# GpSimd gather loop of the edge phase: a one-column scratch write after each chunk, with its own buffer and semaphore

A Trainium2 kernel in raw Bass, reviewed for correctness before it was run.

## The reference

~~~python
import numpy as np
import jax
import jax.numpy as jnp
def _softmax(x, axis=-1):
    return jax.nn.softmax(x, axis=axis)
def _gelu(x):
    return jax.nn.gelu(x, approximate=True)
def _silu(x):
    return jax.nn.silu(x)
def _sigmoid(x):
    return jax.nn.sigmoid(x)
def _layernorm(x, axis=-1, eps=1e-05):
    m = jnp.mean(x, axis=axis, keepdims=True)
    v = jnp.var(x, axis=axis, keepdims=True)
    return (x - m) / jnp.sqrt(v + eps)
def _scatter_add(tgt, idx, src, axis=0):
    return tgt.at[idx].add(src)
def _segment_sum(src, seg, n):
    return jax.ops.segment_sum(src, seg, n)
kernel_name = 'mk_gps_d1_gnn_r16_6e3821'
def setup_inputs(seed: int=0):
    np.random.seed(seed)
    _w = jnp.asarray
    def _rec_inputs():
        import jax
        import jax.numpy as jnp
        _gk = jax.random.key(seed)
        x = -0.000202 + 1 * jax.random.normal(jax.random.fold_in(_gk, 1), (6250, 256), jnp.float32)
        _s = jax.random.randint(jax.random.fold_in(_gk, 2), (50000,), 0, 6250, jnp.int32)
        _d = jax.random.randint(jax.random.fold_in(_gk, 3), (50000,), 0, 6250, jnp.int32)
        _loop = jnp.arange(6250, dtype=jnp.int32)
        src = jnp.concatenate([_s, _d, _loop])
        dst = jnp.concatenate([_d, _s, _loop])
        _o = jnp.argsort(dst, stable=True)
        src = src[_o]
        dst = dst[_o]
        edge_attr_64 = 0.000283511 + 1.00007 * jax.random.normal(jax.random.fold_in(_gk, 11), (106250, 64), jnp.float32)
        return (x, src, dst, edge_attr_64)
    x, src, dst, edge_attr_64 = _rec_inputs()
    def _L0_gnn_setup():
        import jax, jax.numpy as jnp
        import numpy as np
        N_NODES = 25000
        N_EDGES = 18750
        D_NODE = 256
        D_EDGE = 64
        LN_EPS = 0.001
        key = jax.random.key(seed)
        k1, k2, k3, k4 = jax.random.split(key, 4)
        node_features = jax.random.normal(k1, (N_NODES, D_NODE), dtype=jnp.float32)
        edge_index = jax.random.randint(k2, (2, N_EDGES), 0, N_NODES, dtype=jnp.int32)
        edge_features = jax.random.normal(k3, (N_EDGES, D_EDGE), dtype=jnp.float32)
        W = jax.random.normal(k4, (D_NODE + D_EDGE, D_NODE), dtype=jnp.float32) * (1.0 / np.sqrt(D_NODE + D_EDGE))
        b = jnp.zeros((D_NODE,), dtype=jnp.float32)
        gamma = jnp.ones((D_NODE,), dtype=jnp.float32)
        beta = jnp.zeros((D_NODE,), dtype=jnp.float32)
        return {'node_features': node_features, 'edge_index': edge_index, 'edge_features': edge_features, 'W': W, 'b': b, 'gamma': gamma, 'beta': beta}
    _L0_gnn_all = _L0_gnn_setup()
    _L0_gnn_in = {k: v for k, v in _L0_gnn_all.items() if k in ('W', 'b', 'gamma', 'beta')}
    del _L0_gnn_all
    def _L0_mix_setup():
        import jax, jax.numpy as jnp
        import numpy as np
        HEADS = 8
        DIM_HEAD = 64
        EPS = 1e-05
        def _inst_norm_lastdim(t):
            mu = jnp.mean(t, axis=-1, keepdims=True)
            var = jnp.mean(jnp.square(t - mu), axis=-1, keepdims=True)
            return (t - mu) * jax.lax.rsqrt(var + EPS)
        key = jax.random.key(seed)
        k1, k2, k3, k4 = jax.random.split(key, 4)
        b, n, dim = (4, 512, 256)
        inner = HEADS * DIM_HEAD
        x = jax.random.normal(k1, (b, n, dim), dtype=jnp.float32)
        Wqkv = jax.random.normal(k2, (3 * inner, dim), dtype=jnp.float32) * (1.0 / np.sqrt(dim))
        Wout = jax.random.normal(k3, (dim, inner), dtype=jnp.float32) * (1.0 / np.sqrt(inner))
        bout = jax.random.normal(k4, (dim,), dtype=jnp.float32) * 0.01
        return {'x': x, 'Wqkv': Wqkv, 'Wout': Wout, 'bout': bout}
    _L0_mix_all = _L0_mix_setup()
    _L0_mix_in = {k: v for k, v in _L0_mix_all.items() if k in ('Wqkv', 'Wout', 'bout')}
    del _L0_mix_all
    def _L0_ffn_setup():
        import jax, jax.numpy as jnp
        import numpy as np
        B, K, D = (512, 16, 256)
        E = 32
        H = int(D * 0.25)
        key = jax.random.key(seed)
        ks = jax.random.split(key, 7)
        d_rs = D ** (-0.5)
        h_rs = H ** (-0.5)
        x = jax.random.normal(ks[0], (B, K, D), dtype=jnp.float32)
        router_w = jax.random.uniform(ks[1], (E, D), jnp.float32, -d_rs, d_rs)
        router_b = jax.random.uniform(ks[2], (E,), jnp.float32, -d_rs, d_rs)
        W1 = jax.random.uniform(ks[3], (E, D, H), jnp.float32, -h_rs, h_rs)
        b1 = jax.random.uniform(ks[4], (E, H), jnp.float32, -h_rs, h_rs)
        W2 = jax.random.uniform(ks[5], (E, H, D), jnp.float32, -d_rs, d_rs)
        b2 = jax.random.uniform(ks[6], (E, D), jnp.float32, -d_rs, d_rs)
        return {'x': x, 'router_w': router_w, 'router_b': router_b, 'W1': W1, 'b1': b1, 'W2': W2, 'b2': b2}
    _L0_ffn_all = _L0_ffn_setup()
    _L0_ffn_in = {k: v for k, v in _L0_ffn_all.items() if k in ('router_w', 'router_b', 'W1', 'b1', 'W2', 'b2')}
    del _L0_ffn_all
    return {'x': x, 'src': src, 'dst': dst, 'edge_attr_64': edge_attr_64, 'L0_gnn_W': _L0_gnn_in['W'], 'L0_gnn_b': _L0_gnn_in['b'], 'L0_gnn_gamma': _L0_gnn_in['gamma'], 'L0_gnn_beta': _L0_gnn_in['beta'], 'L0_mix_Wqkv': _L0_mix_in['Wqkv'], 'L0_mix_Wout': _L0_mix_in['Wout'], 'L0_mix_bout': _L0_mix_in['bout'], 'L0_ffn_router_w': _L0_ffn_in['router_w'], 'L0_ffn_router_b': _L0_ffn_in['router_b'], 'L0_ffn_W1': _L0_ffn_in['W1'], 'L0_ffn_b1': _L0_ffn_in['b1'], 'L0_ffn_W2': _L0_ffn_in['W2'], 'L0_ffn_b2': _L0_ffn_in['b2']}
def reference(x, src, dst, edge_attr_64, L0_gnn_W, L0_gnn_b, L0_gnn_gamma, L0_gnn_beta, L0_mix_Wqkv, L0_mix_Wout, L0_mix_bout, L0_ffn_router_w, L0_ffn_router_b, L0_ffn_W1, L0_ffn_b1, L0_ffn_W2, L0_ffn_b2):
    import jax
    import jax.numpy as jnp
    def _L0_gnn_ref(node_features, edge_index, edge_features, W, b, gamma, beta):
        import jax, jax.numpy as jnp
        import numpy as np
        N_NODES = 25000
        N_EDGES = 18750
        D_NODE = 256
        D_EDGE = 64
        LN_EPS = 0.001
        source = edge_index[0]
        target = edge_index[1]
        msgs = jnp.concatenate([node_features[source], edge_features], axis=-1)
        msgs = jax.nn.silu(msgs @ W + b)
        out = jax.ops.segment_sum(msgs, target, num_segments=node_features.shape[0])
        mean = jnp.mean(out, axis=-1, keepdims=True)
        var = jnp.mean(jnp.square(out - mean), axis=-1, keepdims=True)
        out = (out - mean) * jax.lax.rsqrt(var + LN_EPS) * gamma + beta
        return out
    def _L0_mix_ref(x, Wqkv, Wout, bout):
        import jax, jax.numpy as jnp
        import numpy as np
        HEADS = 8
        DIM_HEAD = 64
        EPS = 1e-05
        def _inst_norm_lastdim(t):
            mu = jnp.mean(t, axis=-1, keepdims=True)
            var = jnp.mean(jnp.square(t - mu), axis=-1, keepdims=True)
            return (t - mu) * jax.lax.rsqrt(var + EPS)
        b, n, dim = x.shape
        qkv = jnp.einsum('bnc,fc->bnf', x, Wqkv)
        q, k, v = jnp.split(qkv, 3, axis=-1)
        def to_heads(t):
            return t.reshape(b, n, HEADS, DIM_HEAD).transpose(0, 2, 1, 3)
        q, k, v = (to_heads(q), to_heads(k), to_heads(v))
        k = _inst_norm_lastdim(k)
        v = _inst_norm_lastdim(v)
        dots = jnp.einsum('bhnd,bhne->bhde', k, v)
        out = jnp.einsum('bhnd,bhde->bhne', q, dots) / n
        out = out.transpose(0, 2, 1, 3).reshape(b, n, HEADS * DIM_HEAD)
        return jnp.einsum('bnf,cf->bnc', out, Wout) + bout
    def _L0_ffn_ref(x, router_w, router_b, W1, b1, W2, b2):
        import jax, jax.numpy as jnp
        import numpy as np
        B, K, D = (512, 16, 256)
        E = 32
        H = int(D * 0.25)
        xf = x.reshape(-1, D)
        logits = xf @ router_w.T + router_b
        idx = jnp.argmax(logits, axis=-1)
        w1t = jnp.take(W1, idx, axis=0)
        h = jnp.einsum('nd,ndh->nh', xf, w1t) + jnp.take(b1, idx, axis=0)
        h = jax.nn.relu(h)
        w2t = jnp.take(W2, idx, axis=0)
        out = jnp.einsum('nh,nhd->nd', h, w2t) + jnp.take(b2, idx, axis=0)
        out = jax.nn.relu(out)
        return out.reshape(x.shape)
    edge_index = jnp.stack([src, dst])
    xn = _layernorm(x, axis=-1)
    x = x + _L0_gnn_ref(xn, edge_index, edge_attr_64, L0_gnn_W, L0_gnn_b, L0_gnn_gamma, L0_gnn_beta) + _L0_mix_ref(xn[None], L0_mix_Wqkv, L0_mix_Wout, L0_mix_bout)[0]
    x = x + _L0_ffn_ref(_layernorm(x, axis=-1)[None], L0_ffn_router_w, L0_ffn_router_b, L0_ffn_W1, L0_ffn_b1, L0_ffn_W2, L0_ffn_b2)[0]
    return x
_drawn_inputs = setup_inputs
def setup_inputs(seed=0):
    import zlib
    import numpy as np
    out = dict(_drawn_inputs(seed))
    spreads = {'L0_gnn_b': (0.0, 0.1), 'L0_gnn_gamma': (1.0, 0.2), 'L0_gnn_beta': (0.0, 0.1)}
    factors = {'L0_mix_bout': 5.808, 'L0_ffn_b1': 8.0, 'L0_ffn_b2': 3.477}
    for name, (base, spread) in spreads.items():
        noise = np.random.default_rng([zlib.crc32(name.encode()), seed]).standard_normal(out[name].shape)
        drawn = base * np.exp(spread * noise) if base else spread * noise
        out[name] = jnp.asarray(drawn.astype(out[name].dtype))
    for name, factor in factors.items():
        out[name] = (out[name] * factor).astype(out[name].dtype)
    return out
~~~

## The kernel before

This version passed the check below.

Parts that the change does not touch are left out, as marked.

~~~python
from contextlib import ExitStack
import numpy as np
import concourse.bass as bass
from concourse import mybir
ALU = mybir.AluOpType
ACT = mybir.ActivationFunctionType
AX = mybir.AxisListType
F32 = mybir.dt.float32
F32R = mybir.dt.float32r
I32 = mybir.dt.int32
P = 128
N_NODES = 6250
D = 256
KC = D // P
N_EDGES = 106250
D_EDGE = 64
NT = -(-N_NODES // P)
X_LOADS = [(0, 2), (2, 7)] + [(t, t + 7) for t in range(7, NT, 7)]
assert X_LOADS[-1][1] == NT
STORE = 4
STORES = -(-NT // STORE)
XT_PARTS, Y_PARTS = 3, 3
WINDOW = 32
GROUPS = P // WINDOW
QUADS = 3
PAIR = GROUPS // 2
TILES = GROUPS * QUADS
GROUP_EDGES = QUADS * P
SUPER_EDGES = GROUPS * GROUP_EDGES
NS = 2 * -(-N_EDGES // (2 * SUPER_EDGES))
NI = NS // 2
LAST_GROUPS = -(-(N_EDGES - (NS - 1) * SUPER_EDGES) // GROUP_EDGES)
assert 0 < LAST_GROUPS <= GROUPS
NC = NS * QUADS
RING_CHUNKS = 10
RAW_CHUNKS = 5
RAW = RAW_CHUNKS * GROUPS
RAW_GROUP = 8
A_TILES = NT + RAW
RAW_LOADS = [(t, min(t + RAW_GROUP, A_TILES)) for t in range(NT, A_TILES, RAW_GROUP)]
A_LOADS = X_LOADS + RAW_LOADS
RAW_STATS = 40
SS_LAG = 2
KV = 3
KV_UNITS = 2 * NT
KV_AT = 4
CB = 3
CN = NT // CB
C_LAST = NT - CB * (CN - 1)
C_FIRST = NI - CN
STEPS = 2 * QUADS
HEADS = 8
DH = 64
INNER = HEADS * DH
PAIRS = INNER // P
EXPERTS = 32
HID = 64
MEAN, RSTD, NODE = D, D + 1, D + 2
ROW = D + 4
PACK = KC * HID + D + 1
PICK = KC * HID + D
SLOT_TILES = (NT * P + EXPERTS * (P - 1)) // P
PAD_DST = 1 << 20
NO_NODE = 1 << 20
LN_EPS = 1e-5
GNN_EPS = 1e-3
HEAD_EPS = LN_EPS
def program(nc, x, attr, src, dst, base_group, base_row, w_gnn, b_gnn, gamma, beta, wq, wk_t, wv_t,
            wout_t, bout, router_t, router_b, experts, out):
    with ExitStack() as ctx:
        def sb(name, shape, dt=F32):
            return ctx.enter_context(nc.sbuf_tensor(name, shape, dt))
        def sem(name):
            return ctx.enter_context(nc.semaphore(name))
        y_dram = nc.dram_tensor("y_dram", [NT * P, D], F32).ap()
        xt_dram = nc.dram_tensor("xt_dram", [NT, P, D], F32).ap()
        sorted_in = nc.dram_tensor("sorted_in", [SLOT_TILES * P, ROW], F32).ap()
# ... lines 78 to 81 left out
        banks = ctx.enter_context(nc.psum_tensor("banks", [P, 8, 512], F32))
# ... lines 83 to 139 left out
        N_CONSTS = 9
# ... lines 141 to 237 left out
        S = Semaphores()
# ... lines 239 to 242 left out
        EMPTIED = 5
        EMPTIES = SLOT_TILES // EMPTIED
        assert SLOT_TILES == EMPTIED * EMPTIES
        packs = acc.rearrange("p t d -> p (t d)")[:, 0:EXPERTS * PICK].rearrange("p (e n) -> p e n", n=PICK)
        AT_ONCE = 8
        PACK_LOADS = 3 * (EXPERTS // AT_ONCE)
        BLOCKS = P // EXPERTS
# ... lines 250 to 466 left out
            dve.wait_ge(S.step_made, k * 2 + 1)
            dve.tensor_tensor(c_buf.step[:, :], c_buf.step[:, :], c_buf.old[:, :], ALU.subtract).then_inc(S.step_made, 1)
            dve.wait_ge(S.step_made, k * 2 + 2)
            if later(k):
                dve.wait_ge(S.offsets_summed, k)
            for c, value in enumerate((c_buf.pages[:, 0:1], c_buf.step[:, :], c_buf.old[:, :])):
                ins = dve.tensor_scalar(c_buf.spread[:, c, :], ident[0:EXPERTS, 0:EXPERTS], value, None, ALU.mult)
            ins.then_inc(S.spread_made, 1)
            dve.scalar_tensor_tensor(out=c_buf.grown[:, :], in0=c_buf.new[:, :], scalar=0.0, in1=c_buf.step[:, :], op0=ALU.is_gt, op1=ALU.mult)
            dve.scalar_tensor_tensor(out=c_buf.owner_work[:, :], in0=c_buf.page_iota[:, :], scalar=c_buf.bases[:, 1:2], in1=owner[:, :],
                                     op0=ALU.is_ge, op1=ALU.subtract)
            dve.wait_ge(S.spread_made, k + 1)
            dve.tensor_copy(c_buf.pages[:, :], c_buf.pages_after[:, 0:1].to_broadcast([EXPERTS, 2])).then_inc(S.paged, 1)
            dve.wait_ge(S.paged, k * 2 + 1)
            dve.tensor_tensor(c_buf.old[:, :], c_buf.old[:, :], c_buf.grown[:, :], ALU.add)
            dve.scalar_tensor_tensor(out=owner[:, :], in0=c_buf.page_iota[:, :], scalar=c_buf.bases[:, 0:1], in1=c_buf.owner_work[:, :],
                                     op0=ALU.is_ge, op1=ALU.subtract).then_inc(S.paged, 1)
            dve.wait_ge(S.paged, k * 2 + 2)
        def c_slots(dve, n, k, m=CB):
            def link(ins, i):
                ins.then_inc(S.slot_steps, 1)
                dve.wait_ge(S.slot_steps, k * 5 + i)
            wide = [P, m, EXPERTS]
            work, ranks = c_buf.work[:, 0:m, :], c_buf.ranks[:, 0:m, :]
            dve.wait_ge(S.offsets_summed, k + 1)
            dve.tensor_scalar(c_buf.offsets[:, :, :], offsets_region.rearrange("p (c e) -> p c e", c=3), float(P), None, ALU.mult).then_inc(S.offsets_read, 1)
            dve.wait_ge(S.offsets_read, k + 1)
            dve.wait_ge(S.ranks_read, k + 1)
            link(dve.tensor_tensor(work, ranks, c_buf.offsets[:, 0:1, :].to_broadcast(wide), ALU.is_ge), 1)
            link(dve.tensor_tensor(work, work, c_buf.offsets[:, 1:2, :].to_broadcast(wide), ALU.mult), 2)
            link(dve.tensor_tensor(work, work, c_buf.offsets[:, 2:3, :].to_broadcast(wide), ALU.add), 3)
            link(dve.tensor_tensor(work, work, ranks, ALU.add), 4)
            dve.tensor_tensor(work, work, onehot[:, bass.ds(n * CB, m), :], ALU.mult).then_inc(S.slot_steps, 1)
            dve.wait_ge(S.slot_steps, k * 5 + 5)
            dve.tensor_reduce(c_buf.slot_f[:, 0:m], work, AX.X, ALU.add).then_inc(S.slots_made, 1)
            dve.wait_ge(S.slots_made, k * 2 + 1)
            dve.tensor_copy(slot_i[:, bass.ds(n * CB, m)], c_buf.slot_f[:, 0:m]).then_inc(S.slots_made, 1)
        CLEARS = 4
        def c_clear(dve, done):
            dve.memset(owner[:, :], 0.0).then_inc(done, 1)
            dve.memset(c_buf.pages[:, :], 0.0).then_inc(done, 1)
            dve.memset(c_buf.old[:, :], 0.0).then_inc(done, 1)
            dve.tensor_scalar(c_buf.counted[:, :], reversed_iota[:, :], 0.0, None, ALU.mult).then_inc(done, 1)
        def c_pe(pe, n, k, m=CB):
            pe.wait_ge(S.offsets_read, k)
            c_mix(pe, n, k, list(part_of(1, m)) + [0, 1], m)
            c_turn(pe, k, m)
            c_logits(pe, k, m)
            c_count(pe, n, k, m)
            c_after(pe, k)
            c_bases(pe, k)
            c_spread(pe, k)
        def c_act(act, k, m=CB):
            c_root(act, k, 0, m)
            c_root(act, k, 1, m)
            for part in range(2):
                c_copy(act, k, part, m)
        def c_dve(dve, n, k, m=CB):
            c_rows_bias(dve, k, m)
            c_moments(dve, n, k, 0, m)
            c_centre(dve, n, k, m)
            c_sum(dve, n, k, m)
            c_moments(dve, n, k, 1, m)
            c_norm(dve, n, k, m)
            c_choose(dve, n, k, m)
            c_pages(dve, k)
            c_ranks(dve, n, k, m)
            c_offsets(dve, k)
            c_slots(dve, n, k, m)
        with ExitStack() as ctx_b:
            def sb_b(name, shape, dt=F32):
                return ctx_b.enter_context(nc.sbuf_tensor(name, shape, dt))
            w_edge = sb_b("w_edge", [P, D])
            attr_sb = sb_b("attr_sb", [P, 2, QUADS, PAIR, P])
            msg = sb_b("msg", [P, RING_CHUNKS, GROUPS, D])
            ring = msg.rearrange("p c g d -> p (c g d)")
            Y_RING, XN_RING, XT_RING = 12, 4, 12
            WARM_UP = 8
            assert RAW_CHUNKS * GROUPS + Y_RING <= RING_CHUNKS * GROUPS
            y = ring[:, RAW * D:(RAW + Y_RING) * D].rearrange("p (t d) -> p t d", d=D)
            xn = node_work[:, 0:XN_RING, :]
            xt = node_work[:, XN_RING:XN_RING + XT_RING, :]
            mask = sb_b("mask", [P, 2, TILES, WINDOW])
            place_mask = sb_b("place_mask", [P, 2, 2 * P])
            window = sb_b("window", [P, 2, D])
            w_node = place_mask
            b_rows = window[:, 0, :]
            mask_space = mask.rearrange("p h t w -> p (h t w)")
            stats = mask_space[:, 0:A_TILES * 6].rearrange("p (t f) -> p t f", f=6)
            moments = mask_space[:, A_TILES * 6:A_TILES * 8].rearrange("p (t f) -> p t f", f=2)
            rstd = mask_space[:, A_TILES * 8:A_TILES * 9]
            shift = mask_space[:, A_TILES * 9:A_TILES * 10]
            RAW_AT = NT + 1 - RAW
            raw_landed = [sem(f"raw_landed{i}") for i in range(len(RAW_LOADS))]
            def stats_at(i, t):
                lo, hi = A_LOADS[i]
                return max(0, lo - 8 + (t - lo) // 2) if t < NT else RAW_STATS + (t - NT) // 2
            def average_at(i):
                lo, hi = A_LOADS[i]
                return max(0, lo - 5) if lo < NT else stats_at(i, hi - 1)
            def scale_at(i):
                lo, hi = A_LOADS[i]
                return lo - 3 if lo < NT else average_at(i) + 2
            def x_of(t):
                return x_all[:, t, :] if t < NT else acc[:, RAW_AT + t - NT, :]
            def gathers_of(n):
                if n < RAW_CHUNKS:
                    return 0
                return GROUPS if n < NC - QUADS else LAST_GROUPS
            head_var = sb_b("head_var", [P, 2 * HEADS])
            kv_scale = sb_b("kv_scale", [P, HEADS])
            wkv_mean = sb_b("wkv_mean", [P, KC * 2 * HEADS])
            b_steps = sem("b_steps")
            w_edge_landed = sem("w_edge_landed")
            attr_landed = [sem(f"attr_landed{h}") for h in range(2)]
            kv_xt_landed = [sem(f"kv_xt_landed{r}") for r in range(KV)]
            gathered = [sem(f"gathered{c}") for c in range(RING_CHUNKS)]
            edge_summed = sem("edge_summed")
            msg_added = sem("msg_added")
            silu_done = sem("silu_done")
            segments_summed = sem("segments_summed")
            mask_made = sem("mask_made")
            place_made = sem("place_made")
            window_copied = sem("window_copied")
            placed = sem("placed")
            acc_added = sem("acc_added")
            centred_weights = sem("centred_weights")
            kv_multiplied = sem("kv_multiplied")
            kv_copied = sem("kv_copied")
            squared = sem("squared")
            var_summed = sem("var_summed")
            heads_rooted = sem("heads_rooted")
            heads_inverted = sem("heads_inverted")
            scale_made = sem("scale_made")
            v_scaled = sem("v_scaled")
            dots_done = sem("dots_done")
            dots_masked = sem("dots_masked")
            dots_out_summed = sem("dots_out_summed")
            dots_out_copied = sem("dots_out_copied")
            w_mix_summed = sem("w_mix_summed")
            w_mix_made = sem("w_mix_made")
            c_ready = sem("c_ready")
            miss_found = sem("miss_found")
            miss_known = sem("miss_known")
            MASK_DOTS = KV_UNITS + KV_AT + 5
            MIX_DOTS = MASK_DOTS + 2
            MIX_WEIGHTS = MIX_DOTS + 2
            FIND_MISSED = C_FIRST * STEPS
            assert MIX_WEIGHTS + 1 < FIND_MISSED
            def batch_at(n, after):
                n -= (C_FIRST + 1) * STEPS + after
                return n // STEPS if n % STEPS == 0 and 0 <= n // STEPS < CN - 1 else None
            def supertile_at(n, after):
                return (n - after) // QUADS if (n - after) % QUADS == 0 and 0 <= (n - after) // QUADS < NS else None
            PLACE, COPY_WINDOW, ADD_BLOCK = 5, 4, 6
            RING = 16
            HALF = RING // 2
            LOAD = 4
            PICKED = 4
            ITERS = SLOT_TILES // RING
            assert SLOT_TILES == ITERS * RING
            MAIN = ITERS - 1
            tile_expert = sb_b("tile_expert", [P, SLOT_TILES], I32)
            reused = 0
            def in_ring(shape):
                nonlocal reused
                begin, reused = reused, reused + int(np.prod(shape))
                assert reused <= RING_CHUNKS * GROUPS * D
                names = "abc"[:len(shape)]
                return ring[:, begin:reused].rearrange(f"p ({' '.join(names)}) -> p {' '.join(names)}", **dict(zip(names[1:], shape[1:])))
            slot_rows = in_ring([RING, ROW])
            weights = in_ring([PICKED, 2, PICK])
            node = sb_b("node", [P, HALF], I32)
            assert C_LAST == 4
            slot_xf = c_buf.xf.rearrange("p (q a) d -> p q a d", a=2)
            slot_xt = c_buf.xf_t.rearrange("p (q a) d -> p q a d", a=2)
            hidden_t = in_ring([2, P])
            result = in_ring([HALF, D])
            chosen_pairs = sb_b("chosen_pairs", [P, SLOT_TILES // 2])
            spare = onehot.rearrange("p t e -> p (t e)")
            chosen_rows = spare[:, 0:PICKED * P].rearrange("p (q e) -> p q e", e=P)
            b2_split = spare[:, PICKED * P:PICKED * P + D]
            b1_pairs = sb_b("b1_pairs", [P, SLOT_TILES // 2])
            more_f = sb_b("more_f", [P, 1])
            more_i = sb_b("more_i", [P, 1], I32)
            d_steps = sem("d_steps")
            pages_summed = sem("pages_summed")
            experts_known = sem("experts_known")
            biases_made = sem("biases_made")
            chosen_spread = sem("chosen_spread")
            b1_summed = sem("b1_summed")
            b1_made = sem("b1_made")
            rows_landed = [sem(f"rows_landed{part}") for part in range(RING // LOAD)]
            result_stored = [sem(f"result_stored{q}") for q in range(HALF // 2)]
            weights_picked = sem("weights_picked")
            slots_normed = sem("slots_normed")
            slots_turned = sem("slots_turned")
            slots_t_made = sem("slots_t_made")
            hidden_summed = sem("hidden_summed")
            hidden_t_made = sem("hidden_t_made")
            result_summed = sem("result_summed")
            result_made = sem("result_made")
            def run_sync(sp, begin, end, done=0):
                def load(i, part, first=False):
                    if not first:
                        sp.wait_ge(result_made, (i + done) * HALF + (part + 1) * LOAD // 2 - HALF)
                    sp.dma_start(slot_rows[:, part * LOAD:(part + 1) * LOAD, :],
                                 slot_tiles[:, bass.ds(i * RING + part * LOAD, LOAD), :]).then_inc(rows_landed[part], 16)
                for part in range(RING // LOAD):
                    load(begin, part, first=(begin + done == 0))
                if begin + 1 < end:
                    with sp.Fori(begin + 1, end) as i:
                        for part in range(RING // LOAD):
                            load(i, part)
            def run_pool(pool, begin, end, done=0):
                with pool.Fori(begin, end) as i:
                    for c in range(RING):
                        if c % 2 == 0:
                            pool.wait_ge(result_made, (i + done) * HALF + c // 2 + 1)
                            pool.sem_inc(tick, 1)
                        pool.indirect_dma_start(out, bass.IndirectOffsetOnAxis(ap=node[:, c % HALF:c % HALF + 1], axis=0), result[:, c % HALF, :], None,
                                                bounds_check=NT * P - 1, oob_is_err=False).then_inc(result_stored[c % HALF // 2], 16)
                for q in range(HALF // 2):
                    pool.wait_ge(result_stored[q], 2 * 2 * 16 * (end + done))
# ... lines 691 to 778 left out
            def run_vector(dve, begin, end, done=0):
# ... lines 780 to 803 left out
                LAG = 3
# ... lines 805 to 872 left out
            with nc.Block(no_gpsimd_drain=True) as block:
# ... lines 874 to 894 left out
                        sp.dma_start(y_tiles[:, lo:hi, :], y[:, lo % Y_RING:lo % Y_RING + hi - lo, :]).then_inc(y_stored[m % Y_PARTS], 16)
                    sp.dma_start(w_node[:, :, :], w_gnn[0:D, :].rearrange("(k p) n -> p k n", p=P)).then_inc(first_landed, 16)
                    sp.dma_start(b_rows[:, :], b_gnn.to_broadcast([P, D])).then_inc(first_landed, 16)
                    for m in range(STORES - 2):
                        store_xt(m)
                        store_y(m)
                        if m == STORES // 2:
                            for a in range(2):
                                sp.dma_start(w_edge[a * D_EDGE:(a + 1) * D_EDGE, :], w_gnn[D:D + D_EDGE, :]).then_inc(w_edge_landed, 16)
                            load(0)
                    store_xt(STORES - 2)
                    store_y(STORES - 2)
                    store_y(STORES - 1)
                    store_xt(STORES - 1)
                    sp.wait_ge(xn_made, NT)
                    for part in range(Y_PARTS):
                        sp.wait_ge(y_stored[part], 16 * stores_of(part, Y_PARTS))
                    load(1)
                    sp.dma_start(wkv[:, :, 0:INNER], wv_t.rearrange("(k p) n -> p k n", p=P)).then_inc(consts_landed, 16)
                    sp.dma_start(wkv[:, :, INNER:2 * INNER], wk_t.rearrange("(k p) n -> p k n", p=P)).then_inc(consts_landed, 16)
                    sp.dma_start(wq_sb[:, :, :], wq.rearrange("(k p) n -> p k n", p=P)).then_inc(consts_landed, 16)
                    sp.dma_start(wo_sb[:, :, :], wout_t.rearrange("(k p) n -> p k n", p=P)).then_inc(consts_landed, 16)
                    sp.dma_start(gamma_rows[:, :], gamma.to_broadcast([P, D])).then_inc(consts_landed, 16)
                    sp.dma_start(rb_rows[:, :], router_b.to_broadcast([P, EXPERTS])).then_inc(consts_landed, 16)
                    sp.dma_start(router[:, :, :], router_t.rearrange("(k p) n -> p k n", p=P)).then_inc(consts_landed, 16)
                    sp.dma_start(beta_rows[:, :], beta.to_broadcast([P, D])).then_inc(consts_landed, 16)
                    sp.dma_start(bout_rows[:, :], bout.to_broadcast([P, D])).then_inc(consts_landed, 16)
                    for part in range(XT_PARTS):
                        sp.wait_ge(xt_stored[part], 16 * stores_of(part, XT_PARTS))
                    for t in range(KV):
                        load_kv(t)
                    for n in range(NC):
                        s = supertile_at(n, -5)
                        if s is not None and s >= 2:
                            load(s)
                        if n >= KV_AT and n % 2 == 0 and KV <= (n - KV_AT) // 2 + 2 < NT:
                            load_kv((n - KV_AT) // 2 + 2)
                        if n == 0:
                            sp.wait_ge(zeroed, 2)
                        if n % STEPS == 5 and n // STEPS < EMPTIES:
                            empty_slots(sp, n // STEPS)
                        if n == FIND_MISSED:
                            c_load(sp, 0, 0)
                            c_load_rows(sp, 0, 0)
                            load_biases(sp)
                        b = batch_at(n, 2)
                        if b is not None:
                            c_load(sp, b + 1, b + 1, CB if b + 1 < CN - 1 else C_LAST)
                        b = batch_at(n, 5)
                        if b is not None:
                            c_load_rows(sp, b + 1, b + 1, CB if b + 1 < CN - 1 else C_LAST)
                    sp.wait_ge(S.centred, CN)
                    load_packs(sp)
                    begin_sync(sp, 0)
                    run_sync(sp, 0, MAIN)
                @block.gpsimd
                def _(pool):
                    def gather(n):
                        c = n % RING_CHUNKS
                        if n >= RING_CHUNKS:
                            pool.wait_ge(segments_summed, n + 1 - RING_CHUNKS)
                        for g in range(gathers_of(n)):
                            pool.indirect_dma_start(
                                msg[:, c, g, :], None, y_dram,
                                bass.IndirectOffsetOnAxis(ap=src_i[:, n * GROUPS + g:n * GROUPS + g + 1], axis=0)).then_inc(gathered[c], 16)
                    def gather_raw(r):
                        pool.indirect_dma_start(
                            x_of(NT + r), None, x,
                            bass.IndirectOffsetOnAxis(ap=src_i[:, r:r + 1], axis=0)).then_inc(raw_landed[r // RAW_GROUP], 16)
                    def load_x(i):
                        lo, hi = X_LOADS[i]
                        if i >= 2:
                            pool.wait_ge(x_landed[i % 2], 16 * (i // 2))
                        pool.dma_start(x_all[:, lo:hi, :], x_tiles[:, lo:hi, :]).then_inc(x_landed[i % 2], 16)
                    load_x(0)
                    load_x(1)
                    pool.memset(ident[:, :], 0.0).then_inc(pool_consts, 1)
                    pool.memset(tri[:, :], 1.0).then_inc(pool_consts, 1)
                    pool.memset(ones[:, :], 1.0).then_inc(consts_made, 1)
                    pool.memset(eps[:, 0:1], LN_EPS).then_inc(consts_made, 1)
                    pool.memset(eps[:, 1:2], GNN_EPS).then_inc(consts_made, 1)
                    pool.wait_ge(pool_consts, 2)
                    pool.affine_select(out=ident[:, :], in_=ident[:, :], compare_op=ALU.not_equal, fill=1.0, base=0,
                                       pattern=[[-1, P]], channel_multiplier=1).then_inc(consts_made, 1)
                    pool.affine_select(out=tri[:, :], in_=tri[:, :], compare_op=ALU.is_gt, fill=0.0, base=0,
                                       pattern=[[1, P]], channel_multiplier=-1).then_inc(consts_made, 1)
                    pool.iota(iota_i[:, :], [[1, D]], base=0, channel_multiplier=0).then_inc(consts_made, 1)
                    pool.iota(row_i[:, :], [[0, 1]], base=0, channel_multiplier=1).then_inc(consts_made, 1)
                    load_x(2)
                    pool.memset(empty_row[:, :], 0.0).then_inc(zeroed, 1)
                    pool.wait_ge(zeroed, 1)
                    pool.memset(empty_row[:, NODE:NODE + 1], float(NO_NODE)).then_inc(zeroed, 1)
                    pool.iota(tile_iota_i[:, :], [[1, SLOT_TILES]], base=0, channel_multiplier=0).then_inc(acc_cleared, 1)
                    pool.iota(node_i[:, :], [[P, NT]], base=0, channel_multiplier=1).then_inc(acc_cleared, 1)
                    load_x(3)
                    pool.dma_start(src_i[:, :], src).then_inc(src_landed, 16)
                    for i in range(4, len(X_LOADS)):
                        load_x(i)
                    pool.dma_start(dst_i[:, :], dst).then_inc(edges_landed, 16)
                    pool.dma_start(base_i[:, :], base_group.to_broadcast([P, NS * GROUPS])).then_inc(edges_landed, 16)
                    for g in range(GROUPS):
                        pool.dma_start(base_row_i[g * WINDOW:(g + 1) * WINDOW, :],
                                       base_row[g:g + 1, :].to_broadcast([WINDOW, NS])).then_inc(edges_landed, 16)
                    pool.wait_ge(src_landed, 16)
                    for r in range(RAW):
                        gather_raw(r)
                    for part in range(Y_PARTS):
                        pool.wait_ge(y_stored[part], 16 * stores_of(part, Y_PARTS))
                    for n in range(RAW_CHUNKS, NC):
                        gather(n)
                    pool.wait_ge(slots_emptied, 16 * EMPTIES)
                    for t in range(NT):
                        if t % CB == 0 and t // CB < CN:
                            pool.wait_ge(S.slots_made, 2 * (t // CB + 1))
                        scatter_rows(pool, t)
                    run_pool(pool, 0, MAIN)
                @block.tensor
                def _(pe):
                    def edge_products(n):
                        s, k = divmod(n, QUADS)
                        if k == 0:
                            pe.wait_ge(attr_landed[s % 2], (s // 2 + 1) * 32)
                        if n >= 1:
                            pe.wait_ge(msg_added, n)
                        for g in range(PAIR):
                            for a in range(2):
                                rows = slice(a * D_EDGE, (a + 1) * D_EDGE)
                                ins = pe.matmul(banks[:, a, g * D:(g + 1) * D], attr_sb[rows, s % 2, k, g, :],
                                                w_edge[rows, :], start=True, stop=True)
                        ins.then_inc(edge_summed, 1)
                    def segment_sums(n):
                        s, k = divmod(n, QUADS)
                        pe.wait_ge(silu_done, n + 1)
                        if k == 0:
                            pe.wait_ge(mask_made, s + 1)
                            if s >= 2:
                                pe.wait_ge(acc_added, s - 1)
                        for g in range(GROUPS):
                            ins = pe.matmul(banks[g * WINDOW:(g + 1) * WINDOW, 4 + s % 2, 0:D], mask[:, s % 2, k * GROUPS + g, :],
                                            msg[:, n % RING_CHUNKS, g, :], start=(k == 0), stop=(k == QUADS - 1))
                        ins.then_inc(segments_summed, 1)
                    def place_windows(s):
                        pe.wait_ge(window_copied, s + 1)
                        pe.wait_ge(place_made, s + 1)
                        for b in range(2):
                            ins = pe.matmul(banks[:, 4 + s % 2, b * D:(b + 1) * D], place_mask[:, s % 2, b * P:(b + 1) * P],
                                            window[:, s % 2, :], start=True, stop=True)
                        ins.then_inc(placed, 1)
                    def keys_values(u):
                        t, part = divmod(u, 2)
                        if part == 0:
                            pe.wait_ge(kv_xt_landed[t % KV], (t // KV + 1) * 16)
                        if u == 0:
                            pe.wait_ge(consts_landed, 16 * N_CONSTS)
                            pe.wait_ge(centred_weights, KC)
                        if u >= 2:
                            pe.wait_ge(kv_copied, u - 1)
                        for k in range(KC):
                            ins = pe.matmul(banks[:, 2 + u % 2, :], kv_xt[:, t % KV, k * P:(k + 1) * P],
                                            wkv[:, k, part * INNER:(part + 1) * INNER], start=(k == 0), stop=(k == KC - 1))
                        ins.then_inc(kv_multiplied, 1)
                    def dots(t):
                        pe.wait_ge(v_scaled, t + 1)
                        for h in range(HEADS):
                            lanes = slice(h % 2 * DH, (h % 2 + 1) * DH)
                            head = slice(h * DH, (h + 1) * DH)
                            ins = pe.matmul(banks[lanes, 7, head], scaled_v[:, t % KV, head], kv[:, t % KV, INNER + h * DH:INNER + (h + 1) * DH],
                                            start=(t == 0 and h < 2), stop=True, skip_group_check=True)
                        ins.then_inc(dots_done, 1)
                    def mix_dots():
                        pe.wait_ge(dots_masked, 1)
                        for q in range(PAIRS):
                            ins = pe.matmul(banks[:, 6 + q // 2, (q % 2) * D:(q % 2 + 1) * D], dots_blocks[:, q, :], wo_sb[:, q, :],
                                            start=True, stop=True)
                        ins.then_inc(dots_out_summed, 1)
                    def mix_weights():
                        pe.wait_ge(dots_out_copied, 1)
                        for k in range(KC):
                            for q in range(PAIRS):
                                ins = pe.matmul(banks[:, 6, k * D:(k + 1) * D], wq_sb[:, q, k * P:(k + 1) * P], dots_out[:, q, :],
                                                start=(q == 0), stop=(q == PAIRS - 1))
                        ins.then_inc(w_mix_summed, 1)
                    def turn(j):
                        pe.wait_ge(xn_made, j + 1)
                        if j >= 2:
                            pe.wait_ge(xt_made, j - 1)
                        for k in range(KC):
                            ins = pe.transpose(banks[:, j % 2, k * P:(k + 1) * P], xn[:, j % XN_RING, k * P:(k + 1) * P], ident[:, :])
                        ins.then_inc(turned, 1)
                    def multiply(j):
                        pe.wait_ge(xt_made, j + 1)
                        if j >= 4:
                            pe.wait_ge(y_made, j - 3)
                        for k in range(KC):
                            ins = pe.matmul(banks[:, 2 + j % 4, 0:D], xt[:, j % XT_RING, k * P:(k + 1) * P], w_node[:, k, :],
                                            start=(k == 0), stop=(k == KC - 1))
                        ins.then_inc(y_summed, 1)
                    pe.wait_ge(consts_made, 4)
                    for _ in range(WARM_UP):
                        pe.matmul(banks[:, 6, 0:P], ident[:, :], ident[:, :], start=True, stop=True)
                    pe.wait_ge(consts_made, 7)
                    turn(0)
                    pe.wait_ge(first_landed, 16 * 2)
                    for j in range(A_TILES):
                        if j + 1 < A_TILES:
                            turn(j + 1)
                        multiply(j)
                    pe.wait_ge(w_edge_landed, 32)
                    pe.wait_ge(y_made, A_TILES)
                    edge_products(0)
                    for n in range(NC):
                        if n + 1 < NC:
                            edge_products(n + 1)
                        if n >= SS_LAG:
                            segment_sums(n - SS_LAG)
                        s = supertile_at(n, PLACE)
                        if s is not None:
                            place_windows(s)
                        u = n - KV_AT
                        if 0 <= u < KV_UNITS:
                            keys_values(u)
# ... lines 1116 to 1194 left out
                def _(dve):
                    def add_products(n):
                        c = n % RING_CHUNKS
                        dve.wait_ge(edge_summed, n + 1)
                        if n >= RAW_CHUNKS:
                            dve.wait_ge(gathered[c], sum(gathers_of(m) for m in range(c, n + 1, RING_CHUNKS)) * 16)
                        m = msg[:, c, :, :].rearrange("p (b g) d -> p b (g d)", b=2)
# ... lines 1202 to 1322 left out
                    CLEARED = 12
# ... lines 1324 to 1595 left out
            any_missed = nc.values_load(miss_i[0:1, 0:1], min_val=0, max_val=1)
            index_g = sb_b("index_g", [P, 1], I32)
            wanted = sb_b("wanted", [P, 1])
            reused = 0
            attr_g = in_ring([P])[0:D_EDGE, :]
# ... lines 1601 to 1741 left out
def _layout(inputs):
# ... lines 1743 to 1746 left out
    E = NS * SUPER_EDGES
# ... lines 1748 to 1778 left out
def kernel(**inputs):
# ... lines 1780 to 1783 left out
    for name, a in _layout(inputs).items():
        arrays[f"in_{name}"] = a
        args[name] = nc.dram_tensor(f"in_{name}", a.shape, mybir.dt.from_np(a.dtype), kind="ExternalInput").ap()
    args["out"] = nc.dram_tensor("out_0", (NT * P, D), F32, kind="ExternalOutput").ap()
# ... lines 1788 to 1791 left out
~~~

## The change

The GpSimd stream issues the indirect gathers for the edge chunks, from chunk `RAW_CHUNKS` to the last. After each chunk it now also writes zero into `unread`, a new one-column SBUF buffer, and counts the write on a new semaphore, `cell_written`. From the second write on, the engine first waits for the previous one, so consecutive writes to the cell are ordered. The gathers, the ring of message chunks and all other streams keep their instructions.

~~~diff
--- before.py
+++ after.py
@@ -573,11 +573,13 @@
                 if n < RAW_CHUNKS:
                     return 0
                 return GROUPS if n < NC - QUADS else LAST_GROUPS
             head_var = sb_b("head_var", [P, 2 * HEADS])
+            unread = sb_b("unread", [P, 1])
             kv_scale = sb_b("kv_scale", [P, HEADS])
             wkv_mean = sb_b("wkv_mean", [P, KC * 2 * HEADS])
             b_steps = sem("b_steps")
+            cell_written = sem("cell_written")
             w_edge_landed = sem("w_edge_landed")
             attr_landed = [sem(f"attr_landed{h}") for h in range(2)]
             kv_xt_landed = [sem(f"kv_xt_landed{r}") for r in range(KV)]
             gathered = [sem(f"gathered{c}") for c in range(RING_CHUNKS)]
@@ -1001,8 +1003,11 @@
                     for part in range(Y_PARTS):
                         pool.wait_ge(y_stored[part], 16 * stores_of(part, Y_PARTS))
                     for n in range(RAW_CHUNKS, NC):
                         gather(n)
+                        if n > RAW_CHUNKS:
+                            pool.wait_ge(cell_written, n - RAW_CHUNKS)
+                        pool.memset(unread[:, :], 0.0).then_inc(cell_written, 1)
                     pool.wait_ge(slots_emptied, 16 * EMPTIES)
                     for t in range(NT):
                         if t % CB == 0 and t // CB < CN:
                             pool.wait_ge(S.slots_made, 2 * (t // CB + 1))
~~~

## The check

The check is the build for the chip, then a run in the instruction-level simulator with its race detector on. The run must end, and the outputs must be finite and agree with the reference within bounds. The ways it can end:

A. it passes
B. a data race: two accesses to the same memory (SBUF, PSUM or DRAM) that nothing orders, a PSUM bank conflict among them
C. a semaphore race: a wait that different increments can meet, or an increment or clear that is not ordered with a wait and can change what the wait sees
D. deadlock or hang: instructions wait on each other for ever, whether the build finds the cycle, the simulator stops, or the run times out
E. NaN or inf turns up in an output or on the way
F. wrong values: finite, but they differ from the reference by more than the check allows
G. a read of memory that was never written or still holds another tile's data, or an access out of bounds
H. the build refuses the kernel: no space, an operand or instruction that the hardware rules do not allow, or a check of the builder such as low-precision accumulation
I. the chip stops the program with an error

## The review, before the run

**Semaphore count, trip by trip.** `N_EDGES` is 106250 and `SUPER_EDGES` is 4 × 384 = 1536, so `NS` is 2 × 35 = 70 and `NC` is 210. The loop runs n = 5 to 209, which is 205 trips.
- At n = 5 there is no wait, and the memset brings `cell_written` to 1.
- At n = 6 the wait is for 1, and the memset brings it to 2.
- At n = 209 the wait is for 204, and 204 memsets precede it.

Each wait asks for exactly the increments already issued, so none can starve. None can be met by a later increment either, because the next memset stands behind the wait on the same engine. Only this memset increments `cell_written`, and nothing else in the visible code names it. The last value, 205, is never waited for, and nothing shown depends on it.

**Write after write on `unread`.** Every trip writes the same 128 × 4 bytes. Consecutive GpSimd instructions are not a barrier by program order alone, so the wait matters: `pool.wait_ge(cell_written, n - RAW_CHUNKS)` orders each write behind the completed previous one. The first write has no predecessor. There is no reader, so no read of stale or unwritten bytes arises. The code already has the same pattern: `pool.wait_ge(zeroed, 1)` precedes a memset that increments `zeroed`.

**Aliasing.** `unread` is its own `sb_b` tensor held by `ctx_b`. It is not a slice of `ring`, `mask_space`, `node_work` or `spare`, and the later scratch tensors `index_g` and `wanted` are allocated from the same open context. No visible access can overlap it.

**Deadlock.** The new wait depends only on an earlier memset of the same engine, never on a DMA landing or on another engine. `gather(n)` still waits on `segments_summed` for n + 1 − 10, before its DMAs as before. The memset follows the gather's issue, so it cannot hold back the chunk that the PE or Vector stream needs next. After the loop the stream reaches `pool.wait_ge(slots_emptied, 16 * EMPTIES)` as before.

**Existing ordering of the gathers.** `gathered[c]` still receives 16 per indirect DMA, with the same `gathers_of(n)`. The Vector wait sums the same counts. The memset does not touch `msg`, `src_i` or `y_dram`.

**Port sharing.** GpSimd and VectorE share an SBUF port pair, as the Trainium skill's SBUF page states. A memset may therefore stall behind a Vector instruction or delay one. That costs time only; all data ordering here runs through semaphores.

**Legality.** An fp32 memset of an SBUF `[P, 1]` tile on GpSimd is like `pool.memset(eps[:, 0:1], LN_EPS)`, which is already there. PSUM is not involved. Operand alignment is that of an ordinary fp32 tensor.

**End of the block.** The block uses `no_gpsimd_drain=True`. The final memset is followed in the stream by the scatters and `run_pool`, and nothing shown reuses its cell or semaphore afterwards.

**Numerics.** No value that reaches the output changes.

**Least trusted place.** SBUF and semaphore budgets deserve the least trust, because parts of the allocation are not shown. The kernel packs SBUF hard: `msg` alone is 40 KiB per partition, and `stats`, `w_node`, `b_rows` and the phase-D buffers are overlaid on other tensors. The new tensor asks for 4 bytes per partition, plus any padding. It would fail only if the previous version filled SBUF almost to the last byte. One more semaphore looks safe: the visible declarations number well under a hundred, and the hidden ones would have to nearly exhaust the rest.

Chances: A 93%, B 1.5%, C 1%, D 1%, E 0.3%, F 0.4%, G 0.3%, H 2%, I 0.5%.

Forecast: A.

## The result

The version passed the check. It also gave the right result on a Trainium2 chip.

## An earlier try

An earlier version of this change failed with a data race:

~~~text
RaceCondition: Single-core race (core 0)
WRITE(unread) without proper synchronization with prior op WRITE(unread) which is Pool instruction #58, but this WRITE is only synchronized with Pool instructions through #18.
Prior Instruction I-693 :  PL Memset out=[dt.float32@unread_set:[[1, 128], [1, 1]]] mode=Const constant=0 
Current Instruction I-706 :  PL Memset out=[dt.float32@unread_set:[[1, 128], [1, 1]]] mode=Const constant=0 
~~~

From that version to this one:

~~~diff
--- before.py
+++ after.py
@@ -572,18 +572,19 @@
             def gathers_of(n):
                 if n < RAW_CHUNKS:
                     return 0
                 return GROUPS if n < NC - QUADS else LAST_GROUPS
             head_var = sb_b("head_var", [P, 2 * HEADS])
             unread = sb_b("unread", [P, 1])
             kv_scale = sb_b("kv_scale", [P, HEADS])
             wkv_mean = sb_b("wkv_mean", [P, KC * 2 * HEADS])
             b_steps = sem("b_steps")
+            cell_written = sem("cell_written")
             w_edge_landed = sem("w_edge_landed")
             attr_landed = [sem(f"attr_landed{h}") for h in range(2)]
             kv_xt_landed = [sem(f"kv_xt_landed{r}") for r in range(KV)]
             gathered = [sem(f"gathered{c}") for c in range(RING_CHUNKS)]
             edge_summed = sem("edge_summed")
             msg_added = sem("msg_added")
             silu_done = sem("silu_done")
             segments_summed = sem("segments_summed")
             mask_made = sem("mask_made")
@@ -997,19 +998,21 @@
                         pool.dma_start(base_row_i[g * WINDOW:(g + 1) * WINDOW, :],
                                        base_row[g:g + 1, :].to_broadcast([WINDOW, NS])).then_inc(edges_landed, 16)
                     pool.wait_ge(src_landed, 16)
                     for r in range(RAW):
                         gather_raw(r)
                     for part in range(Y_PARTS):
                         pool.wait_ge(y_stored[part], 16 * stores_of(part, Y_PARTS))
                     for n in range(RAW_CHUNKS, NC):
                         gather(n)
-                        pool.memset(unread[:, :], 0.0)
+                        if n > RAW_CHUNKS:
+                            pool.wait_ge(cell_written, n - RAW_CHUNKS)
+                        pool.memset(unread[:, :], 0.0).then_inc(cell_written, 1)
                     pool.wait_ge(slots_emptied, 16 * EMPTIES)
                     for t in range(NT):
                         if t % CB == 0 and t // CB < CN:
                             pool.wait_ge(S.slots_made, 2 * (t // CB + 1))
                         scatter_rows(pool, t)
                     run_pool(pool, 0, MAIN)
                 @block.tensor
                 def _(pe):
                     def edge_products(n):
~~~

## Which parts matter

Each of these was run through the same check:

- the change without its part at lines 1005 to 1005 (from `pool.wait_ge(slots_emptied, 16 * EMPTIES)`) of the kernel before: passed the check

## Why

The change adds 205 writes to one SBUF column and nothing reads them, so the main risk is order between the writes.

**Write against write on `unread`.** All trips write the same 128 cells from GpSimd. What orders them is the pair `pool.wait_ge(cell_written, n - RAW_CHUNKS)` and `pool.memset(unread[:, :], 0.0).then_inc(cell_written, 1)`. The increment sits on the memset itself, so it counts completed writes, and the next write stands behind the wait.

The earlier try decides this place. It had the same buffer and the same memset, but no semaphore, no wait and no increment. The race detector stopped on two memsets of `unread` on the same engine, saying the later one "is only synchronized with Pool instructions through #18" while the earlier write was "Pool instruction #58". The diff from that try to this version adds only the semaphore, the wait and the increment, so program order on one engine did not count as order and this handshake does.

The increment without the wait was not run; by the code it would order nothing, since no instruction would consume it.

**The count.** `NC` is 210 and the loop starts at `RAW_CHUNKS` = 5, so it makes 205 trips. The trip at n = 5 skips the wait through `if n > RAW_CHUNKS:`. At n = 6 the wait asks for 1 and one memset stands before it; at n = 209 it asks for 204 and 204 stand before it.

Two slips lie close by, neither run. Asking for one more would make each wait need the increment of the memset behind it on the same engine, and GpSimd would stop at n = 6. Asking for one less would let a memset start before its direct predecessor had finished, which is again the unordered pair that the earlier try reported.

**Gathers.** `gather(n)` is unchanged, with its wait on `segments_summed` and its increments of `gathered[c]`. The memset touches neither `msg` nor `src_i`, and its wait names only an earlier instruction of the same engine, so it adds no cycle with Tensor or Vector.

**Space.** The two declarations cost at least 4 bytes per partition and one semaphore. The run that left out the part before `pool.wait_ge(slots_emptied, 16 * EMPTIES)` kept the declarations and dropped the wait and the memset; it passed, as did the full change, so both fit.

**What the evidence does not settle.** The run with the part left out removes wait and memset together, so it says nothing about the wait alone; only the earlier try bears on it, and that try lacked the increment and the semaphore too. The message stops at one pair of writes, and no run shows whether later pairs, behind the waits on `segments_summed` from n = 10 on, would also have been reported. No run measures what the extra instructions cost.

## On a chip

The version also gave the right result on a Trainium2 chip. By the code that result could not have exposed a lost order on `unread`, because every write stores zero and nothing reads it; the order rests on the wait, and the evidence for it on the simulator's detector. The cost on the chip is open: the Trainium skill's SBUF page says GpSimd and VectorE share a port pair held for a whole instruction, and nothing shown times these memsets.

## The review in hindsight

The forecast was right. The deciding step was "Consecutive GpSimd instructions are not a barrier by program order alone, so the wait matters", together with the count over n = 5, 6 and 209. The earlier try bears it out: without that handshake the detector reported two memsets of `unread` on the same engine.

Its named least trusted place, the SBUF and semaphore budgets, was closed by the runs: the declarations alone passed, and so did the full change.

One phrase is a little strong: the memset "cannot hold back the chunk that the PE or Vector stream needs next". The wait and memset of trip n stand before the gathers of trip n + 1 on the same engine, so they can delay their issue. That touches time only and does not affect the forecast.

## What to carry to other kernels

When a change makes one engine other than TensorE write the same cells in every trip of a loop, look for a wait that covers the previous write's completion, or an explicit drain, even if nothing reads the cells and every write stores the same value. The race detector reported such a pair on GpSimd when only program order stood between them. Then count the first and last trip, so that each wait asks for exactly the increments already issued ahead of it.
